# A change to a kernel

A Trainium2 kernel in raw Bass. Each change is traced through the code before it is run; then its result is given, and at the end why.

## The inputs

From the reference program:

~~~python
kernel_name = 'mk_xattn_ffn_d1_seqx_r8_f685d3'
~~~

The reference program's inputs, by name, type and shape:

~~~text
x: float32 [4, 256, 256]
ctx_512: float32 [4, 256, 64]
L0_xattn_Wq: float32 [64, 64]
L0_xattn_Wk: float32 [64, 64]
L0_xattn_gamma_raw: float32 []
L0_ffn_gate_w: float32 [8, 256]
L0_ffn_w1: float32 [8, 128, 256]
L0_ffn_w2: float32 [8, 256, 128]
L0_ffn_w3: float32 [8, 128, 256]
L0_ffn_ws1: float32 [128, 256]
L0_ffn_ws2: float32 [256, 128]
L0_ffn_ws3: float32 [128, 256]
~~~

## The kernel

This version passes the check below. Parts that the changes do not touch are left out, as marked.

~~~python
import concourse.bass as bass
from concourse import mybir
from contextlib import ExitStack
F32 = mybir.dt.float32
F32R = mybir.dt.float32r
I32 = mybir.dt.int32
ALU = mybir.AluOpType
ACT = mybir.ActivationFunctionType
AXIS = mybir.AxisListType
P = 128
B = 4
LAST = B - 1
N = 256
D = 256
DC = 64
HEADS = 4
T = N // P
KD = D // P
E = 8
INTER = 128
TOPK = int(N * 0.3)
SIM_SCALE = 1.0 / (float(DC // HEADS) ** 0.5 * HEADS)
LOWEST = -3.0e38
ROUNDS = (TOPK + 7) // 8
WINDOW = 16
AIM = TOPK - WINDOW // 2 - 1
FIRST_PIVOT = 0.6
DENSITY = 118.0
SECOND_STEP = 0.8
STEP = 0.5 / DENSITY
STEP2 = STEP * SECOND_STEP
BIAS = float(N - 2 * AIM)
FILL = 6
SLOTS = 1 + E // 2
HIT_COL = 128
def experts_of(slot):
    return [0] if slot == 0 else [2 * slot - 1, 2 * slot]
def attention_ffn(nc, x, ctxT, wqkT, gamma, gateT, w1t, w3t, w2t, ws1t, ws3t, ws2t, out):
    es = ExitStack()
    with es:
        def sb(name, shape, dt=F32):
            return es.enter_context(nc.sbuf_tensor(name, shape, dt))
        def pb(name):
            return es.enter_context(nc.psum_tensor(name, [P, 512], F32))
        def sem(name):
            return es.enter_context(nc.semaphore(name))
        gates = [nc.dram_tensor(f"gates_{b}", (2, P, T, E // 2), F32).ap() for b in range(B)]
# ... lines 48 to 62 left out
        plus_half = sb("plus_half", [P, T])
        above = sb("above", [P, T, WINDOW])
# ... lines 65 to 72 left out
        mv0 = [sb(f"mv0_{b}", [P, T, 2]) for b in range(B)]
        dev = [sb(f"dev_{b}", [P, T]) for b in range(B)]
        step = [sb(f"step_{b}", [P, T]) for b in range(B)]
# ... lines 76 to 78 left out
        neg_base = [sb(f"neg_base_{b}", [P, T]) for b in range(B)]
        pivot_base = [sb(f"pivot_base_{b}", [P, T]) for b in range(B)]
        pivot_part = [sb(f"pivot_part_{b}", [P, T]) for b in range(B)]
        var0 = [sb(f"var0_{b}", [P, T]) for b in range(B)]
        mean1 = sb("mean1", [P, T])
        neg_pivot = [[sb(f"neg_pivot_{b}_{i}", [P, T]) for i in range(2)] for b in range(B)]
        sides = [[sb(f"sides_{i}_{t}", [P, N]) for t in range(T)] for i in range(2)]
        balance = [[sb(f"balance_{b}_{i}", [P, T]) for i in range(2)] for b in range(B)]
        pivot = [sb(f"pivot_{b}", [P, T]) for b in range(B)]
        first_delta = sb("first_delta", [P, T])
        count = sb("count", [P, T])
        not_over = sb("not_over", [P, T])
        not_under = sb("not_under", [P, T])
        score_sum = sb("score_sum", [P, T])
        score_sq = sb("score_sq", [P, T])
        mean_sq = sb("mean_sq", [P, T])
        squares = [sb(f"squares{t}", [P, N]) for t in range(T)]
        over = sb("over", [P, T, N])
        near = sb("near", [P, T, WINDOW])
        hit = sb("hit", [P, T])
        hits = sb("hits", [1, 1], I32)
        kth_pick = sb("kth_pick", [P, T, WINDOW])
        kth = sb("kth", [P, T])
        sig = [sb(f"sig_{b}", [P, T, N]) for b in range(B)]
        masked = sb("masked", [P, T, N])
# ... lines 104 to 151 left out
        ps_first = [ps_c, ps_y]
# ... lines 153 to 161 left out
        dve_self = sem("dve_self")
# ... lines 163 to 166 left out
        above_ready = sem("above_ready")
# ... lines 168 to 179 left out
        first_sim = sem("first_sim")
        first_stats = sem("first_stats")
        sim_ready = sem("sim_ready")
        sim_copied = sem("sim_copied")
        tanh_ready = sem("tanh_ready")
        sig_ready = sem("sig_ready")
        sums_ready = sem("sums_ready")
        stats0_ready = sem("stats0_ready")
        dev0_ready = sem("dev0_ready")
        pivot0_ready = sem("pivot0_ready")
        balance0_ready = sem("balance0_ready")
        pivot1_ready = sem("pivot1_ready")
        part_ready = sem("part_ready")
        balance1_ready = sem("balance1_ready")
        pivot_ready = sem("pivot_ready")
        count_ready = sem("count_ready")
        kth_ready = sem("kth_ready")
        hit_ready = sem("hit_ready")
        hits_ready = sem("hits_ready")
        hits_taken = sem("hits_taken")
        fallback = [sem(f"fallback{b}") for b in range(B)]
# ... lines 201 to 203 left out
        masked_ready = sem("masked_ready")
# ... lines 205 to 234 left out
        def index(b, s):
            return SLOTS * b + s
        def gated(b, s):
            return 4 * b + s
        def width(s):
            return N * len(experts_of(s))
# ... lines 241 to 266 left out
            def store(b):
                sp.wait_ge(fin_ready, T * (b + 1))
                sp.dma_start(out[b].rearrange("(t p) d -> p t d", p=P), fin[b % 2][:, :, :]).then_inc(out_done, 16)
            def store_tile(b, t):
                sp.wait_ge(fin_ready, T * b + t + 1)
                sp.dma_start(out[b, t * P:(t + 1) * P, :], fin[b % 2][:, t, :]).then_inc(out_done, 16)
# ... lines 273 to 280 left out
        def _(pool):
            done = [0]
            def link(ins):
                done[0] += 1
                ins.then_inc(pool_self, 1)
                pool.wait_ge(pool_self, done[0])
            def lower_up(s, a):
                e = slice(experts_of(s)[0], experts_of(s)[-1] + 1)
                pool.wait_ge(up_hi_ready, 2 * s + a + 1)
                nc.gpsimd.tensor_tensor(up_lo[:, e, a], up_raw[:, e, a], up_hi[:, e, a].bitcast(F32),
                                        ALU.subtract).then_inc(up_lo_ready, 1)
            def lower_down(s):
                ps = experts_of(s)
                a, z_ = ps[0], ps[-1] + 1
                pool.wait_ge(dn_hi_ready, s + 1)
                nc.gpsimd.tensor_tensor(dn_lo[:, a:z_], dn_raw[:, a:z_], dn_hi[:, a:z_].bitcast(F32),
                                        ALU.subtract).then_inc(dn_lo_ready, 1)
            def lower_gate():
                pool.wait_ge(gate_hi, 1)
                nc.gpsimd.tensor_tensor(gate_r[:, :, 1, :], gate_sb[:, :, :], gate_r[:, :, 0, :].bitcast(F32),
                                        ALU.subtract).then_inc(gate_ready, 1)
            def norm1(b):
                pool.wait_ge(stats1_ready, b + 1)
                link(nc.gpsimd.tensor_scalar(var1[:, :], mv1[b][:, :, 1], 1e-5, None, ALU.add))
                link(nc.gpsimd.tensor_tensor(rs1[:, :], var1[:, :], minus_half[:, :], ALU.pow))
                if b == 0:
                    pool.wait_ge(gamma_ready, 1)
                link(nc.gpsimd.tensor_scalar(c1[:, :], rs1[:, :], g_rest[:, 0:1], None, ALU.mult))
                nc.gpsimd.tensor_scalar(sc1[b][:, :], c1[:, :], 1.0, None, ALU.add)
                link(nc.gpsimd.tensor_tensor(mc1[:, :], mv1[b][:, :, 0], c1[:, :], ALU.mult))
                nc.gpsimd.tensor_scalar(bi1[b][:, :], mc1[:, :], -1.0, None, ALU.mult).then_inc(scale1_ready, 1)
            def deviation0():
                pool.wait_ge(stats0_ready, 1)
                link(nc.gpsimd.tensor_tensor(dev[0][:, :], mv0[0][:, :, 1], plus_half[:, :], ALU.pow))
                nc.gpsimd.tensor_scalar(step[0][:, :], dev[0][:, :], 1.0 / DENSITY, None, ALU.mult).then_inc(dev0_ready, 1)
            def steps(b):
                if b == 1:
                    pool.wait_ge(sums_ready, 1)
                    link(nc.gpsimd.tensor_scalar(mean1[:, :], score_sum[:, :], 1.0 / N, None, ALU.mult))
                    link(nc.gpsimd.tensor_tensor(mean_sq[:, :], mean1[:, :], mean1[:, :], ALU.mult))
                    link(nc.gpsimd.tensor_tensor(var0[b][:, :], score_sq[:, :], mean_sq[:, :], ALU.subtract))
                    var, mean = var0[b][:, :], mean1[:, :]
                else:
                    pool.wait_ge(stats0_ready, b)
                    var, mean = mv0[b][:, :, 1], mv0[b][:, :, 0]
                link(nc.gpsimd.tensor_tensor(dev[b][:, :], var, plus_half[:, :], ALU.pow))
                for i, k in enumerate((-FIRST_PIVOT, -FIRST_PIVOT - STEP * BIAS, FIRST_PIVOT + (STEP + STEP2) * BIAS)):
                    nc.gpsimd.tensor_scalar(offset[b][i][:, :], dev[b][:, :], k, None, ALU.mult).then_inc(pool_self, 1)
                    done[0] += 1
                for k, dst in ((STEP, step[b]), (-STEP, neg_step[b]), (STEP2, step2[b])):
                    nc.gpsimd.tensor_scalar(dst[:, :], dev[b][:, :], k, None, ALU.mult)
                pool.wait_ge(pool_self, done[0])
                for i, (dst, op) in enumerate(((neg_pivot[b][0], ALU.subtract), (neg_base[b], ALU.subtract),
                                               (pivot_base[b], ALU.add))):
                    last = nc.gpsimd.tensor_tensor(dst[:, :], offset[b][i][:, :], mean, op)
                last.then_inc(pivot0_ready, 1)
            def find_hits(b):
                pool.wait_ge(count_ready, b + 1)
                nc.gpsimd.tensor_scalar(not_over[:, :], count[:, :], float(TOPK - 1), None, ALU.is_le)
                link(nc.gpsimd.tensor_scalar(not_under[:, :], count[:, :], float(TOPK - WINDOW), None, ALU.is_ge))
                if b >= 1:
                    pool.wait_ge(hits_ready, b)
                nc.gpsimd.tensor_tensor(hit[:, :], not_over[:, :], not_under[:, :], ALU.mult).then_inc(hit_ready, 1)
            def add_masked(b):
                pool.wait_ge(norm1_done, b + 1)
                pool.wait_ge(masked_ready, T * (b + 1))
                nc.gpsimd.tensor_tensor(base[:, :, :], ln1[:, :, :], masked[:, :, :],
                                        ALU.add).then_inc(base_ready, 1)
            def norm2(b):
                pool.wait_ge(stats2_ready, b + 1)
                link(nc.gpsimd.tensor_scalar(var2[:, :], mv2[:, :, 1], 1e-5, None, ALU.add))
                if b == 0:
                    nc.gpsimd.tensor_tensor(rs2[:, :], var2[:, :], minus_half[:, :], ALU.pow).then_inc(rs2_ready, 1)
                else:
                    link(nc.gpsimd.tensor_tensor(rs2[:, :], var2[:, :], minus_half[:, :], ALU.pow))
                    link(nc.gpsimd.tensor_tensor(mrs2[:, :], mv2[:, :, 0], rs2[:, :], ALU.mult))
                    nc.gpsimd.tensor_scalar(nb2[:, :], mrs2[:, :], -1.0, None, ALU.mult).then_inc(rs2_ready, 1)
            def gate(b, s):
                i, k = index(b, s), gated(b, s) - 1
                pool.wait_ge(prod_ready, i + 1)
                pool.wait_ge(weights_in[(s - 1) // 2], 16 * (b + 1))
                if k >= 2:
                    pool.wait_ge(glo_ready, k - 1)
                w = weights[(s - 1) // 2][:, :].rearrange("p (q t e) -> p e t q", q=P, t=T)
                e = 2 * ((s - 1) % 2)
                nc.gpsimd.tensor_tensor(gc[k % 2][:, :].rearrange("p (n t q) -> p n t q", n=2, t=T),
                                        prod[s][:, :].rearrange("p (n t q) -> p n t q", n=2, t=T),
                                        w[:, e:e + 2], ALU.mult).then_inc(gc_ready, 1)
            def make_ones():
                nc.gpsimd.memset(ones[:, :], 1.0).then_inc(ones_ready, 1)
            def make_halves():
                nc.gpsimd.memset(plus_half[:, :], 0.5).then_inc(pool_self, 1)
                nc.gpsimd.memset(minus_half[:, :], -0.5).then_inc(pool_self, 1)
                done[0] += 2
                pool.wait_ge(pool_self, done[0])
            def make_ident():
                nc.gpsimd.memset(ident[:, :], 0.0).then_inc(ident_ready, 1)
                pool.wait_ge(ident_ready, 1)
                nc.gpsimd.affine_select(out=ident[:, :], in_=ident[:, :], compare_op=ALU.not_equal, fill=1.0, base=0,
                                        pattern=[[-1, P]], channel_multiplier=1).then_inc(ident_ready, 1)
            def make_ranks():
                nc.gpsimd.iota(above[:, :, :], pattern=[[0, T], [-1, WINDOW]], base=TOPK - 1, channel_multiplier=0,
                               allow_small_or_imprecise_dtypes=True).then_inc(above_ready, 1)
            def make_routing_consts():
                nc.gpsimd.memset(lgx[:, :, :], LOWEST)
                nc.gpsimd.memset(take[:, :, :], LOWEST).then_inc(consts_ready, 1)
            make_ones()
            make_halves()
            make_ident()
            make_ranks()
            make_routing_consts()
            lower_gate()
            deviation0()
            norm1(0)
            find_hits(0)
            lower_up(0, 0)
            lower_up(0, 1)
            steps(1)
            lower_up(1, 0)
            lower_up(1, 1)
            lower_up(2, 0)
            lower_up(2, 1)
            norm2(0)
# ... lines 404 to 443 left out
        def _(act):
# ... lines 445 to 448 left out
            def upper_up(s, a):
                e = slice(experts_of(s)[0], experts_of(s)[-1] + 1)
                act.wait_ge(w_in[s], 48)
                nc.scalar.activation(up_hi[:, e, a], up_raw[:, e, a], ACT.Copy).then_inc(up_hi_ready, 1)
            def upper_down(s):
                ps = experts_of(s)
                a, z_ = ps[0], ps[-1] + 1
                act.wait_ge(w_in[s], 48)
                nc.scalar.activation(dn_hi[:, a:z_], dn_raw[:, a:z_], ACT.Copy).then_inc(dn_hi_ready, 1)
            def copy_q0():
                act.wait_ge(qk_ready, 1)
                nc.scalar.activation(qkT[0][0:DC, 0, :], ps_qk[0][0:DC, 0:N], ACT.Copy).then_inc(qk_copied, 1)
            def tanh_first():
                for t in range(T):
                    act.wait_ge(first_stats, t + 1)
                    last = nc.scalar.activation(sig[0][:, t, :], ps_first[t][:, 0:N], ACT.Tanh, scale=SIM_SCALE / 2)
                last.then_inc(tanh_ready, 1)
            def copy_qk(b):
                act.wait_ge(qk_ready, b + 1)
                for a in range(2):
                    nc.scalar.activation(qkT[b][0:DC, a, :], ps_qk[b][a * DC:(a + 1) * DC, 0:N], ACT.Copy)\
                        .then_inc(qk_copied, 1)
            def copy_scores(b):
                v = ps_sim[b][:, :].rearrange("p (t n) -> p t n", t=T)
                act.wait_ge(sim_ready, b)
                for t in range(T):
                    nc.scalar.activation(scores[b][:, t, :], v[:, t, :], ACT.Copy).then_inc(sim_copied, 1)
                nc.scalar.activation(sig[b][:, :, :], v, ACT.Tanh, scale=SIM_SCALE / 2).then_inc(tanh_ready, 1)
# ... lines 477 to 487 left out
            def sigmoid(b):
                act.wait_ge(tanh_ready, b + 1)
                if b == 0:
                    act.wait_ge(gamma_ready, 1)
                nc.scalar.activation(sig[b][:, :, :], sig[b][:, :, :], ACT.Identity, bias=g_quarter[:, 0:1],
                                     scale=g_quarter[:, 0:1]).then_inc(sig_ready, 1)
            def normed1(b):
                act.wait_ge(scale1_ready, b + 1)
# ... lines 496 to 504 left out
            def first_balance(b):
                act.wait_ge(pivot0_ready, b)
                if b >= 2:
                    act.wait_ge(balance0_ready, T * (b - 1))
                for t in range(T):
                    nc.scalar.activation(sides[0][t][:, :], scores[b][:, t, :], ACT.Sign,
                                         bias=neg_pivot[b][0][:, t:t + 1],
                                         accum_out=balance[b][0][:, t:t + 1]).then_inc(balance0_ready, 1)
            def second_balance(b):
                if b >= 2:
# ... lines 515 to 523 left out
                for t in range(T):
                    act.wait_ge(pivot1_ready, T * (b - 1) + t + 1)
                    nc.scalar.activation(sides[1][t][:, :], scores[b][:, t, :], ACT.Sign,
                                         bias=neg_pivot[b][1][:, t:t + 1],
                                         accum_out=balance[b][1][:, t:t + 1]).then_inc(balance1_ready, 1)
            def last_pivot(b):
                for t in range(T):
                    act.wait_ge(balance1_ready, T * (b - 1) + t + 1)
                    act.wait_ge(part_ready, T * (b - 1) + t + 1)
                    last = nc.scalar.activation(pivot[b][:, t:t + 1], balance[b][1][:, t:t + 1], ACT.Identity,
                                                bias=pivot_part[b][:, t:t + 1], scale=step2[b][:, t:t + 1])
                last.then_inc(pivot_ready, 1)
            def normed2(b):
                act.wait_ge(rs2_ready, b + 1)
                for t in range(T):
                    nc.scalar.activation(z[:, t, :], x1[b % 3][:, t, :], ACT.Identity, bias=nb2[:, t:t + 1],
                                         scale=rs2[:, t:t + 1]).then_inc(z_ready, 1)
            def high_z(b):
                act.wait_ge(zT_ready, b + 1)
                if b >= 2:
                    act.wait_ge(u_ready, index(b - 1, 0))
                    act.wait_ge(logits_ready, b - 1)
                nc.scalar.activation(z_hi[b % 2][:, :, :], ps_b[:, :].rearrange("p (k n) -> p k n", k=KD),
                                     ACT.Copy).then_inc(zhi_ready, 1)
            def silu(b, s):
                i, w = index(b, s), width(s)
                act.wait_ge(h_ready, i + 1)
                if i >= 2:
                    act.wait_ge(prod_ready, i - 1)
                nc.scalar.activation(sil[i % 2][:, :w], ps_h[i % 2][:, :w], ACT.Silu).then_inc(silu_ready, 1)
            def high_g(b, s):
# ... lines 555 to 561 left out
                src = gs if s == 0 else gc[(gated(b, s) - 1) % 2]
                nc.scalar.activation(g_hi[s][:, :], src[:, :], ACT.Copy).then_inc(ghi0_ready if s == 0 else ghi_ready, 1)
            def tanh_logits(b):
                act.wait_ge(lgd_ready, b + 1)
                if b >= 1:
                    act.wait_ge(exp_ready, b)
                nc.scalar.activation(th[:, :, :], lgd[:, :, :], ACT.Tanh, scale=0.5).then_inc(th_ready, 1)
            def tanh_gamma():
                act.wait_ge(gamma_in, 16)
                nc.scalar.activation(g_tanh[:, :], gamma_sb[:, :], ACT.Tanh, scale=0.5).then_inc(gamma_tanh, 1)
            def upper_gate():
                act.wait_ge(gate_in, 16)
                nc.scalar.activation(gate_r[:, :, 0, :], gate_sb[:, :, :], ACT.Copy).then_inc(gate_hi, 1)
            copy_q0()
            tanh_first()
            tanh_gamma()
            copy_qk(1)
            upper_gate()
            copy_qk(2)
            copy_qk(3)
            upper_up(0, 0)
            upper_up(0, 1)
            copy_scores_summed()
            upper_up(1, 0)
            upper_up(1, 1)
            sigmoid(0)
            normed1(0)
# ... lines 589 to 668 left out
        def _(dve):
            done = [0]
            near_mark = [0] * T
            def link(ins):
                done[0] += 1
                ins.then_inc(dve_self, 1)
                dve.wait_ge(dve_self, done[0])
            def stats(src, st, mv, ready):
                for t in range(T):
                    last = nc.vector.bn_stats(st[:, t, :], src[:, t, :])
                link(last)
                for t in range(T):
                    last = nc.vector.bn_aggr(mv[:, t, :], st[:, t, :])
                last.then_inc(ready, 1)
            def zero_rows():
                nc.vector.memset(wqk_sb[DC:P, :, :], 0.0)
                nc.vector.memset(ctx_sb[DC:P, 0:N], 0.0)
                nc.vector.memset(qkT[0][DC:P, :, :], 0.0).then_inc(rows_ready, 1)
                nc.vector.memset(ctx_sb[DC:P, N:], 0.0)
                for b in range(1, B):
                    last = nc.vector.memset(qkT[b][DC:P, :, :], 0.0)
                last.then_inc(rows_ready, 1)
            def norm1(b):
                dve.wait_ge(x_in[b], 16)
                stats(x_sb[:, b], st1[b], mv1[b], stats1_ready)
            def copy_k0():
                dve.wait_ge(qk_ready, 1)
                nc.vector.tensor_copy(qkT[0][0:DC, 1, :], ps_qk[0][DC:2 * DC, 0:N]).then_inc(k0_copied, 1)
            def first_score_stats():
                for t in range(T):
                    dve.wait_ge(first_sim, t + 1)
                    nc.vector.bn_stats(st0[0][:, t, :], ps_first[t][:, 0:N]).then_inc(first_stats, 1)
                dve.wait_ge(first_stats, T)
                for t in range(T):
                    last = nc.vector.bn_aggr(mv0[0][:, t, :], st0[0][:, t, :])
                last.then_inc(stats0_ready, 1)
            def score_stats(b):
                for t in range(T):
                    dve.wait_ge(sim_copied, T * (b - 1) + t + 1)
                    last = nc.vector.bn_stats(st0[b][:, t, :], scores[b][:, t, :])
                link(last)
                for t in range(T):
                    last = nc.vector.bn_aggr(mv0[b][:, t, :], st0[b][:, t, :])
                last.then_inc(stats0_ready, 1)
            def scores_of(b, t):
                return ps_first[t][:, 0:N] if b == 0 else scores[b][:, t, :]
            def over_of(b):
                bank = {0: None, 1: ps_y}.get(b, ps_b)
                return over[:, :, :] if b == 0 else bank[:, :].rearrange("p (t n) -> p t n", t=T)
            def count_over(b):
                for t in range(T):
                    last = nc.vector.tensor_scalar(over_of(b)[:, t, :], scores_of(b, t), pivot[b][:, t:t + 1], 0.0,
                                                   ALU.is_gt, ALU.add, accum_out=count[:, t:t + 1])
                return last
            def pivots0():
                dve.wait_ge(dev0_ready, 1)
                link(nc.vector.scalar_tensor_tensor(pivot[0][:, :], dev[0][:, :], FIRST_PIVOT, mv0[0][:, :, 0],
                                                    ALU.mult, ALU.add))
                dve.wait_ge(tanh_ready, 1)
                for aim_step in (1.0, SECOND_STEP):
                    link(count_over(0))
                    link(nc.vector.tensor_scalar(first_delta[:, :], count[:, :], float(AIM), aim_step,
                                                 ALU.subtract, ALU.mult))
                    link(nc.vector.tensor_tensor(first_delta[:, :], first_delta[:, :], step[0][:, :], ALU.mult))
                    link(nc.vector.tensor_tensor(pivot[0][:, :], pivot[0][:, :], first_delta[:, :], ALU.add))
            def count_above(b):
                if b >= 1:
                    dve.wait_ge(pivot_ready, b)
                    dve.wait_ge(hit_ready, b)
                if b == 1:
                    dve.wait_ge(masked_ready, T)
                if b >= 2:
                    dve.wait_ge(zlo_ready, b)
                count_over(b).then_inc(count_ready, 1)
            def drop_above(b):
                dve.wait_ge(count_ready, b + 1)
                for t in range(T):
                    nc.vector.scalar_tensor_tensor(left[:, t, :], over_of(b)[:, t, :], LOWEST, scores_of(b, t),
                                                   ALU.mult, ALU.add).then_inc(dve_self, 1)
                    done[0] += 1
                    near_mark[t] = done[0]
            def take_near(b, r):
                for t in range(T):
                    if r > 0:
                        dve.wait_ge(dve_self, near_mark[t])
                        nc.vector.match_replace(out=left[:, t, :], in_to_replace=near[:, t, 8 * r - 8:8 * r],
                                                in_values=left[:, t, :], imm_value=LOWEST).then_inc(dve_self, 1)
                        done[0] += 1
                        near_mark[t] = done[0]
                for t in range(T):
                    dve.wait_ge(dve_self, near_mark[t])
                    nc.vector.max(near[:, t, 8 * r:8 * r + 8], left[:, t, :]).then_inc(dve_self, 1)
                    done[0] += 1
                    near_mark[t] = done[0]
            def pick_kth(b):
                if b == 0:
                    dve.wait_ge(above_ready, 1)
                for t in range(T):
                    dve.wait_ge(dve_self, near_mark[t])
                    last = nc.vector.scalar_tensor_tensor(kth_pick[:, t, :], above[:, t, :], count[:, t:t + 1],
                                                          near[:, t, :], ALU.is_equal, ALU.mult,
                                                          accum_out=kth[:, t:t + 1])
                last.then_inc(kth_ready, 1)
                dve.wait_ge(kth_ready, b + 1)
            def read_hits(b):
                dve.wait_ge(hits_ready, b + 1)
                nc.vector.tensor_copy(hits[:, :], ps_a[0:1, HIT_COL:HIT_COL + 1]).then_inc(hits_taken, 1)
            def check_hits(b):
                dve.wait_ge(hits_taken, b + 1)
                all_hits = dve.value_load(hits[0:1, 0:1], min_val=0, max_val=N)
                with dve.If(all_hits < N):
                    n = 0
                    for t in range(T):
                        dve.wait_ge(dve_self, near_mark[t])
                        nc.vector.tensor_copy(left[:, t, :], scores_of(b, t)).then_inc(fallback[b], 1)
                        n += 1
                    for r in range(ROUNDS - 1):
                        for t in range(T):
                            dve.wait_ge(fallback[b], n - 1)
                            nc.vector.max(top8[:, t, :], left[:, t, :]).then_inc(fallback[b], 1)
                            n += 1
                        for t in range(T):
                            dve.wait_ge(fallback[b], n - 1)
                            nc.vector.match_replace(out=left[:, t, :], in_to_replace=top8[:, t, :],
                                                    in_values=left[:, t, :], imm_value=LOWEST)\
                                .then_inc(fallback[b], 1)
                            n += 1
                    nc.vector.memset(count[:, :], float(8 * (ROUNDS - 1))).then_inc(fallback[b], 1)
                    n += 1
                    dve.wait_ge(fallback[b], n)
                    for t in range(T):
                        nc.vector.max(near[:, t, 0:8], left[:, t, :]).then_inc(fallback[b], 1)
                        n += 1
                    dve.wait_ge(fallback[b], n)
            def mask(b):
                dve.wait_ge(sig_ready, b + 1)
                for t in range(T):
                    nc.vector.scalar_tensor_tensor(masked[:, t, :], scores_of(b, t), kth[:, t:t + 1],
                                                   sig[b][:, t, :], ALU.is_ge, ALU.mult).then_inc(masked_ready, 1)
            def add_masked0():
                dve.wait_ge(norm1_done, 1)
                dve.wait_ge(masked_ready, T)
                nc.vector.tensor_tensor(base[:, :, :], masked[:, :, :],
                                        ps_ln[:, :].rearrange("p (t n) -> p t n", t=T), ALU.add).then_inc(base_ready, 1)
            def residual1(b):
                dve.wait_ge(maskT_ready, b + 1)
                dve.wait_ge(base_ready, b + 1)
                nc.vector.tensor_tensor(x1[b % 3][:, :, :], base[:, :, :],
                                        ps_a[:, :].rearrange("p (t n) -> p t n", t=T), ALU.add).then_inc(x1_ready, 1)
                dve.wait_ge(x1_ready, b + 1)
                stats(x1[b % 3], st2, mv2, stats2_ready)
            def norm2_first():
                dve.wait_ge(rs2_ready, 1)
                dve.wait_ge(stats2_ready, 1)
                for t in range(T):
                    nc.vector.tensor_scalar(z[:, t, :], x1[0][:, t, :], mv2[:, t, 0:1], rs2[:, t:t + 1],
                                            ALU.subtract, ALU.mult).then_inc(z_ready, 1)
            def low_z(b):
                dve.wait_ge(zhi_ready, b + 1)
                nc.vector.tensor_tensor(z_lo[b % 2][:, :, :], ps_b[:, :].rearrange("p (k n) -> p k n", k=KD),
                                        z_hi[b % 2][:, :, :].bitcast(F32), ALU.subtract).then_inc(zlo_ready, 1)
            def route_a(b):
                if b == 0:
                    dve.wait_ge(consts_ready, 1)
                dve.wait_ge(logits_ready, b + 1)
                nc.vector.tensor_reduce(lgx[:, :, 0:E],
                                        ps_c[:, 0:T * 2 * E].rearrange("p (t a e) -> p t e a", t=T, a=2),
                                        axis=AXIS.X, op=ALU.add).then_inc(lgx_ready, 1)
                dve.wait_ge(lgx_ready, b + 1)
                for t in range(T):
# ... lines 839 to 842 left out
                nc.vector.tensor_tensor(lgd[:, :, :], lgx[:, :, 0:E], lg8[:, :, 0:1].broadcast_to([P, T, E]),
                                        ALU.subtract).then_inc(lgd_ready, 1)
                link(nc.vector.tensor_copy(take[:, :, 0:2], lg8[:, :, 0:2]))
                for t in range(T):
# ... lines 847 to 850 left out
            def route_b(b):
                dve.wait_ge(th_ready, b + 1)
                link(nc.vector.tensor_scalar(th_below[:, :, :], th[:, :, :], -1.0, 1.0, ALU.mult, ALU.add))
                link(nc.vector.reciprocal(th_below[:, :, :], th_below[:, :, :]))
                nc.vector.scalar_tensor_tensor(ex[:, :, :], th[:, :, :], 1.0, th_below[:, :, :],
                                               ALU.add, ALU.mult).then_inc(exp_ready, 1)
                dve.wait_ge(exp_ready, b + 1)
                nc.vector.tensor_reduce(exs[:, :], ex[:, :, :], axis=AXIS.X, op=ALU.add).then_inc(dve_self, 1)
                done[0] += 1
                nc.vector.tensor_tensor(exc[:, :, :], ex[:, :, :], chosen[:, :, :], ALU.mult)
                dve.wait_ge(dve_self, done[0])
                link(nc.vector.reciprocal(exr[:, :], exs[:, :]))
                if b >= 1:
                    dve.wait_ge(gates_out, 16 * b)
                nc.vector.tensor_tensor(comb[:, :, :, :].rearrange("p i t e -> p t i e"),
                                        exc[:, :, :].rearrange("p t (i e) -> p t i e", i=2),
                                        exr[:, :].unsqueeze(2).unsqueeze(3).broadcast_to([P, T, 2, E // 2]),
                                        ALU.mult).then_inc(comb_ready, 1)
            def gate_values(b, s):
                i, w = index(b, s), width(s)
                dve.wait_ge(silu_ready, i + 1)
                dve.wait_ge(u_ready, i + 1)
                if s == 0 and b >= 1:
                    dve.wait_ge(ghi0_ready, b)
                    dve.wait_ge(glo0_ready, b)
                elif b >= 1:
                    dve.wait_ge(gc_ready, gated(b - 1, s))
                dst = gs if s == 0 else prod[s]
                nc.vector.tensor_tensor(dst[:, :w], sil[i % 2][:, :w], ps_u[i % 2][:, :w],
                                        ALU.mult).then_inc(prod_ready, 1)
            def low_g(b, s):
                i = index(b, s)
                if s == 0:
                    dve.wait_ge(ghi0_ready, b + 1)
                else:
                    dve.wait_ge(ghi_ready, gated(b, s))
                if b >= 1:
                    dve.wait_ge(down_done, i - SLOTS + 1)
                src = gs if s == 0 else gc[(gated(b, s) - 1) % 2]
                nc.vector.tensor_tensor(g_lo[s][:, :], src[:, :], g_hi[s][:, :].bitcast(F32),
                                        ALU.subtract).then_inc(glo0_ready if s == 0 else glo_ready, 1)
            def residual2(b):
                dve.wait_ge(down_done, index(b + 1, 0))
                if b >= 2:
                    dve.wait_ge(out_done, 16 * (b - 1))
                nc.vector.tensor_tensor(fin[b % 2][:, :, :], x1[b % 3][:, :, :],
                                        ps_y[:, :].rearrange("p (t d) -> p t d", t=T), ALU.add).then_inc(fin_ready, T)
            def residual2_tile(b, t):
                dve.wait_ge(last_tile, t + 1)
                if t == 0:
                    dve.wait_ge(out_done, 16 * (b - 1))
                src = ps_a if t == 1 else ps_y
                nc.vector.tensor_tensor(fin[b % 2][:, t, :], x1[b % 3][:, t, :], src[:, t * D:(t + 1) * D],
                                        ALU.add).then_inc(fin_ready, 1)
            def gamma_parts():
                dve.wait_ge(gamma_tanh, 1)
                nc.vector.tensor_scalar(g_rest[:, :], g_tanh[:, :], -0.5, 0.5, ALU.mult, ALU.add)
                nc.vector.tensor_scalar(g_quarter[:, :], g_tanh[:, :], 0.125, 0.125, ALU.mult, ALU.add)\
                    .then_inc(gamma_ready, 1)
            zero_rows()
            copy_k0()
            first_score_stats()
            norm1(0)
            gamma_parts()
            pivots0()
            count_above(0)
            drop_above(0)
            take_near(0, 0)
            take_near(0, 1)
            read_hits(0)
            check_hits(0)
            pick_kth(0)
            mask(0)
            add_masked0()
            residual1(0)
            count_above(1)
            norm2_first()
            drop_above(1)
            low_z(0)
            take_near(1, 0)
            norm1(1)
            route_a(0)
            gate_values(0, 0)
            take_near(1, 1)
            score_stats(2)
            read_hits(1)
            check_hits(1)
            pick_kth(1)
            mask(1)
            gate_values(0, 1)
            route_b(0)
            low_g(0, 0)
            norm1(2)
            residual1(1)
            gate_values(0, 2)
            score_stats(3)
            norm1(3)
            gate_values(0, 3)
# ... lines 949 to 951 left out
            for b in range(1, LAST):
                low_g(b - 1, 2)
                gate_values(b, 0)
                route_a(b)
                count_above(b + 1)
                low_g(b - 1, 3)
                drop_above(b + 1)
                take_near(b + 1, 0)
                gate_values(b, 1)
                take_near(b + 1, 1)
                read_hits(b + 1)
                route_b(b)
                check_hits(b + 1)
                pick_kth(b + 1)
                mask(b + 1)
                low_g(b - 1, 4)
                gate_values(b, 2)
                low_g(b, 0)
                residual1(b + 1)
                gate_values(b, 3)
                low_z(b + 1)
                residual2(b - 1)
                low_g(b, 1)
                gate_values(b, 4)
# ... lines 976 to 994 left out
        def _(pe):
            def keep_warm(n):
                pe.wait_ge(ones_ready, 1)
                for _ in range(n):
                    nc.tensor.matmul(ps_u[1][:, 0:P], ones[:, :], ones[:, :], start=True, stop=True)
# ... lines 1000 to 1008 left out
            def similar0():
                pe.wait_ge(qk_copied, 1)
                pe.wait_ge(k0_copied, 1)
                for t in range(T):
                    nc.tensor.matmul(ps_first[t][:, 0:N], qkT[0][:, 0, t * P:(t + 1) * P], qkT[0][:, 1, :],
                                     start=True, stop=True).then_inc(first_sim, 1)
# ... lines 1015 to 1022 left out
            def sum_hits(b):
# ... lines 1024 to 1028 left out
                for t in range(T):
                    last = nc.tensor.matmul(ps_a[:, HIT_COL:HIT_COL + 1], ones[:, :], hit[:, t:t + 1],
                                            start=(t == 0), stop=(t == T - 1))
                last.then_inc(hits_ready, 1)
            def transpose_masked(b):
                if b == 0:
                    pe.wait_ge(ident_ready, 2)
                pe.wait_ge(hits_taken, b + 1)
                for t in range(T):
                    pe.wait_ge(masked_ready, T * b + t + 1)
                    for j in range(T):
                        last = nc.tensor.transpose(ps_a[:, j * N + t * P:j * N + (t + 1) * P],
                                                   masked[:, t, j * P:(j + 1) * P], ident[:, :])
                last.then_inc(maskT_ready, 1)
            def transpose_z(b):
                if b == 0:
                    pe.wait_ge(tanh_ready, 2)
                else:
                    pe.wait_ge(zlo_ready, b)
                for t in range(T):
# ... lines 1049 to 1053 left out
            def logits(b):
                if b == 0:
                    pe.wait_ge(gate_ready, 1)
                    pe.wait_ge(masked_ready, T)
                else:
                    pe.wait_ge(lgx_ready, b)
# ... lines 1060 to 1071 left out
            def up(b, s):
# ... lines 1073 to 1075 left out
                if i == 0:
                    pe.wait_ge(base_ready, 1)
                    pe.wait_ge(tanh_ready, 3)
                if i == 1:
                    pe.wait_ge(tanh_ready, 4)
                if i >= 2:
                    pe.wait_ge(silu_ready, i - 1)
# ... lines 1083 to 1124 left out
            def down(b, s):
                down_wait(b, s)
                for n, e in enumerate(experts_of(s)):
                    for t in range(T):
                        last = down_tile(b, s, n, e, t)
                last.then_inc(down_done, 1)
            def down_last():
                down_wait(LAST, SLOTS - 1)
                for t in range(T):
                    for n, e in enumerate(experts_of(SLOTS - 1)):
                        last = down_tile(LAST, SLOTS - 1, n, e, t)
                    last.then_inc(last_tile, 1)
# ... lines 1137 to 1188 left out
def kernel(**inputs):
# ... lines 1190 to 1193 left out
    def up_layout(w):
        e = w.shape[0]
        return w.transpose(2, 0, 1).reshape(KD, P, e, INTER).transpose(1, 2, 0, 3)
# ... lines 1197 to 1211 left out
    args = [nc.dram_tensor(k, v.shape, mybir.dt.from_np(v.dtype), kind="ExternalInput").ap()
            for k, v in arrays.items()]
    args.append(nc.dram_tensor("out_x", (B, N, D), F32, kind="ExternalOutput").ap())
# ... lines 1215 to 1218 left out
~~~

## The check

Each version is built for the chip and then run in the instruction-level simulator with its race detector on. The run must end, and the outputs must be finite and agree with the reference within bounds. A version can fail by a data race, a semaphore race, a deadlock, NaN or inf, wrong values, a read of memory that it has not written, or a refusal by the build. The simulator fills memory that was never written with NaN and refuses most reads of bytes that still belong to an earlier tile. The race detector takes semaphore waits and drains, with what follows from them, as order. Queue order serves between TensorE's matmuls and transposes, except in the row-tile case below; on another engine it does not order a compute instruction's write after an earlier compute instruction's read, whatever the distance. It also counts as data races, when nothing orders them, two engines on one PSUM bank and 32-partition quadrant, reads included; two matmuls from different row tiles of one tiling mode into one bank and quadrant; and two Pool instructions in which different Q7 cores both read or both write the same 16 partitions, the cores being counted from each operand's start partition. A wait on an engine's compute instruction covers its earlier compute instructions. Most reads of SBUF or PSUM bytes last written under another tensor's name are refused, padding included.

## Change 1, to the kernel above

~~~diff
--- before.py
+++ after.py
@@ -85,7 +85,22 @@
         sides = [[sb(f"sides_{i}_{t}", [P, N]) for t in range(T)] for i in range(2)]
         balance = [[sb(f"balance_{b}_{i}", [P, T]) for i in range(2)] for b in range(B)]
         pivot = [sb(f"pivot_{b}", [P, T]) for b in range(B)]
-        first_delta = sb("first_delta", [P, T])
+        aim0 = sb("aim0", [P, T])
+        aim1 = sb("aim1", [P, T])
+        part0 = sb("part0", [P, T])
+        scale_a = sb("scale_a", [P, T])
+        scale_b = sb("scale_b", [P, T])
+        shift_a = sb("shift_a", [P, T])
+        shift_b = sb("shift_b", [P, T])
+        step_a = sb("step_a", [P, T])
+        step_b = sb("step_b", [P, T])
+        shifted_a = sb("shifted_a", [P, T])
+        shifted_b = sb("shifted_b", [P, T])
+        from_a = sb("from_a", [P, T])
+        from_b = sb("from_b", [P, T])
+        lean = sb("lean", [P, 2])
+        lean_sides = [sb(f"lean_sides{i}", [P, N]) for i in range(2)]
+        looked = sb("looked", [P, 1])
         count = sb("count", [P, T])
         not_over = sb("not_over", [P, T])
         not_under = sb("not_under", [P, T])
@@ -186,6 +201,13 @@
         sums_ready = sem("sums_ready")
         stats0_ready = sem("stats0_ready")
         dev0_ready = sem("dev0_ready")
+        aim_ready = sem("aim_ready")
+        span_ready = sem("span_ready")
+        lean_ready = sem("lean_ready")
+        lean_aim_ready = sem("lean_aim_ready")
+        lean_part_ready = sem("lean_part_ready")
+        lean_pivot_ready = sem("lean_pivot_ready")
+        checked = sem("checked")
         pivot0_ready = sem("pivot0_ready")
         balance0_ready = sem("balance0_ready")
         pivot1_ready = sem("pivot1_ready")
@@ -311,8 +333,15 @@
                 nc.gpsimd.tensor_scalar(bi1[b][:, :], mc1[:, :], -1.0, None, ALU.mult).then_inc(scale1_ready, 1)
             def deviation0():
                 pool.wait_ge(stats0_ready, 1)
-                link(nc.gpsimd.tensor_tensor(dev[0][:, :], mv0[0][:, :, 1], plus_half[:, :], ALU.pow))
-                nc.gpsimd.tensor_scalar(step[0][:, :], dev[0][:, :], 1.0 / DENSITY, None, ALU.mult).then_inc(dev0_ready, 1)
+                nc.gpsimd.tensor_tensor(dev[0][:, :], mv0[0][:, :, 1], plus_half[:, :], ALU.pow).then_inc(dev0_ready, 1)
+            def spans0():
+                pool.wait_ge(dev0_ready, 1)
+                nc.gpsimd.tensor_tensor(step_a[:, :], dev[0][:, :], scale_a[:, :], ALU.mult)
+                nc.gpsimd.tensor_tensor(step_b[:, :], dev[0][:, :], scale_b[:, :], ALU.mult)
+                nc.gpsimd.tensor_tensor(shifted_a[:, :], dev[0][:, :], shift_a[:, :], ALU.mult)
+                link(nc.gpsimd.tensor_tensor(shifted_b[:, :], dev[0][:, :], shift_b[:, :], ALU.mult))
+                nc.gpsimd.tensor_tensor(from_a[:, :], shifted_a[:, :], mv0[0][:, :, 0], ALU.add)
+                nc.gpsimd.tensor_tensor(from_b[:, :], shifted_b[:, :], mv0[0][:, :, 0], ALU.add).then_inc(span_ready, 1)
             def steps(b):
                 if b == 1:
                     pool.wait_ge(sums_ready, 1)
@@ -344,6 +373,7 @@
             def add_masked(b):
                 pool.wait_ge(norm1_done, b + 1)
                 pool.wait_ge(masked_ready, T * (b + 1))
+                pool.wait_ge(checked, b + 1)
                 nc.gpsimd.tensor_tensor(base[:, :, :], ln1[:, :, :], masked[:, :, :],
                                         ALU.add).then_inc(base_ready, 1)
             def norm2(b):
@@ -373,6 +403,14 @@
                 nc.gpsimd.memset(minus_half[:, :], -0.5).then_inc(pool_self, 1)
                 done[0] += 2
                 pool.wait_ge(pool_self, done[0])
+            def make_spans():
+                for dst, counted, balanced in ((scale_a, 2 * STEP, -STEP), (scale_b, 2 * STEP2, -STEP2),
+                                               (shift_a, FIRST_PIVOT - 2 * STEP * AIM, FIRST_PIVOT + STEP * BIAS),
+                                               (shift_b, FIRST_PIVOT - 2 * (STEP + STEP2) * AIM,
+                                                FIRST_PIVOT + (STEP + STEP2) * BIAS)):
+                    nc.gpsimd.memset(dst[:, 0:1], counted)
+                    last = nc.gpsimd.memset(dst[:, 1:2], balanced)
+                link(last)
             def make_ident():
                 nc.gpsimd.memset(ident[:, :], 0.0).then_inc(ident_ready, 1)
                 pool.wait_ge(ident_ready, 1)
@@ -389,8 +427,10 @@
             make_ident()
             make_ranks()
             make_routing_consts()
+            make_spans()
             lower_gate()
             deviation0()
+            spans0()
             norm1(0)
             find_hits(0)
             lower_up(0, 0)
@@ -533,6 +573,25 @@
                     last = nc.scalar.activation(pivot[b][:, t:t + 1], balance[b][1][:, t:t + 1], ACT.Identity,
                                                 bias=pivot_part[b][:, t:t + 1], scale=step2[b][:, t:t + 1])
                 last.then_inc(pivot_ready, 1)
+            def lean_first():
+                act.wait_ge(aim_ready, 1)
+                nc.scalar.activation(lean_sides[0][:, :], ps_first[1][:, 0:N], ACT.Sign, bias=aim0[:, 1:2], scale=-1.0,
+                                     accum_out=lean[:, 0:1]).then_inc(lean_ready, 1)
+            def lean_second():
+                act.wait_ge(lean_ready, 1)
+                act.wait_ge(span_ready, 1)
+                nc.scalar.activation(aim1[:, 1:2], lean[:, 0:1], ACT.Identity, bias=from_a[:, 1:2],
+                                     scale=step_a[:, 1:2]).then_inc(lean_aim_ready, 1)
+                nc.scalar.activation(part0[:, 1:2], lean[:, 0:1], ACT.Identity, bias=from_b[:, 1:2],
+                                     scale=step_a[:, 1:2]).then_inc(lean_part_ready, 1)
+                act.wait_ge(lean_aim_ready, 1)
+                nc.scalar.activation(lean_sides[1][:, :], ps_first[1][:, 0:N], ACT.Sign, bias=aim1[:, 1:2], scale=-1.0,
+                                     accum_out=lean[:, 1:2]).then_inc(lean_ready, 1)
+            def lean_last():
+                act.wait_ge(lean_ready, 2)
+                act.wait_ge(lean_part_ready, 1)
+                nc.scalar.activation(pivot[0][:, 1:2], lean[:, 1:2], ACT.Identity, bias=part0[:, 1:2],
+                                     scale=step_b[:, 1:2]).then_inc(lean_pivot_ready, 1)
             def normed2(b):
                 act.wait_ge(rs2_ready, b + 1)
                 for t in range(T):
@@ -575,7 +634,10 @@
             copy_q0()
             tanh_first()
             tanh_gamma()
+            lean_first()
             copy_qk(1)
+            lean_second()
+            lean_last()
             upper_gate()
             copy_qk(2)
             copy_qk(3)
@@ -720,17 +782,33 @@
                     last = nc.vector.tensor_scalar(over_of(b)[:, t, :], scores_of(b, t), pivot[b][:, t:t + 1], 0.0,
                                                    ALU.is_gt, ALU.add, accum_out=count[:, t:t + 1])
                 return last
-            def pivots0():
+            def aims0():
                 dve.wait_ge(dev0_ready, 1)
-                link(nc.vector.scalar_tensor_tensor(pivot[0][:, :], dev[0][:, :], FIRST_PIVOT, mv0[0][:, :, 0],
-                                                    ALU.mult, ALU.add))
-                dve.wait_ge(tanh_ready, 1)
-                for aim_step in (1.0, SECOND_STEP):
-                    link(count_over(0))
-                    link(nc.vector.tensor_scalar(first_delta[:, :], count[:, :], float(AIM), aim_step,
-                                                 ALU.subtract, ALU.mult))
-                    link(nc.vector.tensor_tensor(first_delta[:, :], first_delta[:, :], step[0][:, :], ALU.mult))
-                    link(nc.vector.tensor_tensor(pivot[0][:, :], pivot[0][:, :], first_delta[:, :], ALU.add))
+                nc.vector.scalar_tensor_tensor(aim0[:, :], dev[0][:, :], FIRST_PIVOT, mv0[0][:, :, 0],
+                                               ALU.mult, ALU.add).then_inc(aim_ready, 1)
+            def count_first(t, at):
+                return nc.vector.tensor_scalar(over[:, t, :], scores_of(0, t), at[:, t:t + 1], 0.0,
+                                               ALU.is_gt, ALU.add, accum_out=count[:, t:t + 1])
+            def narrow0(i):
+                if i == 0:
+                    dve.wait_ge(aim_ready, 1)
+                    dve.wait_ge(tanh_ready, 1)
+                    link(count_first(0, aim0))
+                    dve.wait_ge(span_ready, 1)
+                    nc.vector.tensor_scalar(part0[:, 0:1], count[:, 0:1], step_a[:, 0:1], from_b[:, 0:1],
+                                            ALU.mult, ALU.add)
+                    link(nc.vector.tensor_scalar(aim1[:, 0:1], count[:, 0:1], step_a[:, 0:1], from_a[:, 0:1],
+                                                 ALU.mult, ALU.add))
+                else:
+                    link(count_first(0, aim1))
+                    link(nc.vector.tensor_scalar(pivot[0][:, 0:1], count[:, 0:1], step_b[:, 0:1], part0[:, 0:1],
+                                                 ALU.mult, ALU.add))
+            def count_last0(t):
+                if t == 1:
+                    dve.wait_ge(lean_pivot_ready, 1)
+                last = count_first(t, pivot[0])
+                if t == 1:
+                    last.then_inc(count_ready, 1)
             def count_above(b):
                 if b >= 1:
                     dve.wait_ge(pivot_ready, b)
@@ -760,26 +838,33 @@
                     nc.vector.max(near[:, t, 8 * r:8 * r + 8], left[:, t, :]).then_inc(dve_self, 1)
                     done[0] += 1
                     near_mark[t] = done[0]
-            def pick_kth(b):
-                if b == 0:
-                    dve.wait_ge(above_ready, 1)
-                for t in range(T):
-                    dve.wait_ge(dve_self, near_mark[t])
-                    last = nc.vector.scalar_tensor_tensor(kth_pick[:, t, :], above[:, t, :], count[:, t:t + 1],
-                                                          near[:, t, :], ALU.is_equal, ALU.mult,
-                                                          accum_out=kth[:, t:t + 1])
-                last.then_inc(kth_ready, 1)
-                dve.wait_ge(kth_ready, b + 1)
+            def pick_kth(t):
+                return nc.vector.scalar_tensor_tensor(kth_pick[:, t, :], above[:, t, :], count[:, t:t + 1],
+                                                      near[:, t, :], ALU.is_equal, ALU.mult,
+                                                      accum_out=kth[:, t:t + 1])
+            def mask(b, t):
+                return nc.vector.scalar_tensor_tensor(masked[:, t, :], scores_of(b, t), kth[:, t:t + 1],
+                                                      sig[b][:, t, :], ALU.is_ge, ALU.mult)
             def read_hits(b):
                 dve.wait_ge(hits_ready, b + 1)
                 nc.vector.tensor_copy(hits[:, :], ps_a[0:1, HIT_COL:HIT_COL + 1]).then_inc(hits_taken, 1)
-            def check_hits(b):
+            def select(b):
+                if b == 0:
+                    dve.wait_ge(above_ready, 1)
+                for t in range(T):
+                    dve.wait_ge(dve_self, near_mark[t])
+                    last = pick_kth(t)
+                last.then_inc(kth_ready, 1)
                 dve.wait_ge(hits_taken, b + 1)
                 all_hits = dve.value_load(hits[0:1, 0:1], min_val=0, max_val=N)
+                dve.wait_ge(kth_ready, b + 1)
+                dve.wait_ge(sig_ready, b + 1)
+                for t in range(T):
+                    mask(b, t).then_inc(masked_ready, 1)
                 with dve.If(all_hits < N):
                     n = 0
+                    dve.wait_ge(masked_ready, T * (b + 1))
                     for t in range(T):
-                        dve.wait_ge(dve_self, near_mark[t])
                         nc.vector.tensor_copy(left[:, t, :], scores_of(b, t)).then_inc(fallback[b], 1)
                         n += 1
                     for r in range(ROUNDS - 1):
@@ -800,11 +885,15 @@
                         nc.vector.max(near[:, t, 0:8], left[:, t, :]).then_inc(fallback[b], 1)
                         n += 1
                     dve.wait_ge(fallback[b], n)
-            def mask(b):
-                dve.wait_ge(sig_ready, b + 1)
-                for t in range(T):
-                    nc.vector.scalar_tensor_tensor(masked[:, t, :], scores_of(b, t), kth[:, t:t + 1],
-                                                   sig[b][:, t, :], ALU.is_ge, ALU.mult).then_inc(masked_ready, 1)
+                    for t in range(T):
+                        pick_kth(t).then_inc(fallback[b], 1)
+                        n += 1
+                    dve.wait_ge(fallback[b], n)
+                    for t in range(T):
+                        mask(b, t).then_inc(fallback[b], 1)
+                        n += 1
+                    dve.wait_ge(fallback[b], n)
+                nc.vector.memset(looked[:, :], 0.0).then_inc(checked, 1)
             def add_masked0():
                 dve.wait_ge(norm1_done, 1)
                 dve.wait_ge(masked_ready, T)
@@ -912,15 +1001,16 @@
             first_score_stats()
             norm1(0)
             gamma_parts()
-            pivots0()
-            count_above(0)
+            aims0()
+            narrow0(0)
+            narrow0(1)
+            count_last0(0)
+            count_last0(1)
             drop_above(0)
             take_near(0, 0)
             take_near(0, 1)
             read_hits(0)
-            check_hits(0)
-            pick_kth(0)
-            mask(0)
+            select(0)
             add_masked0()
             residual1(0)
             count_above(1)
@@ -934,9 +1024,7 @@
             take_near(1, 1)
             score_stats(2)
             read_hits(1)
-            check_hits(1)
-            pick_kth(1)
-            mask(1)
+            select(1)
             gate_values(0, 1)
             route_b(0)
             low_g(0, 0)
@@ -961,9 +1049,7 @@
                 take_near(b + 1, 1)
                 read_hits(b + 1)
                 route_b(b)
-                check_hits(b + 1)
-                pick_kth(b + 1)
-                mask(b + 1)
+                select(b + 1)
                 low_g(b - 1, 4)
                 gate_values(b, 2)
                 low_g(b, 0)
@@ -1036,6 +1122,7 @@
                 pe.wait_ge(hits_taken, b + 1)
                 for t in range(T):
                     pe.wait_ge(masked_ready, T * b + t + 1)
+                    pe.wait_ge(checked, b + 1)
                     for j in range(T):
                         last = nc.tensor.transpose(ps_a[:, j * N + t * P:j * N + (t + 1) * P],
                                                    masked[:, t, j * P:(j + 1) * P], ident[:, :])
~~~

### Trace

1. Diff by hunk.
 - Tensors: `first_delta` goes. New are `aim0`, `aim1`, `part0`, `scale_*`, `shift_*`, `step_*`, `shifted_*`, `from_*` [P,2], `lean`, `lean_sides` (two [P,256]) and `looked`.
 - Semaphores: `aim_ready`, `span_ready`, `lean_ready`, `lean_aim_ready`, `lean_part_ready`, `lean_pivot_ready` and `checked` are added.
 - Pool: `deviation0` now writes only `dev[0]`; `spans0` and `make_spans` are new; `add_masked` also waits `checked`.
 - Pool order: `make_spans`, `lower_gate`, `deviation0`, `spans0`.
 - ACT: `lean_first` and `lean_second` read `ps_first[1]` (ps_y), and `lean_second` and `lean_last` write column 1 of `aim1`, `part0` and `pivot[0]`.
 - ACT order: `tanh_gamma`, `lean_first`, `copy_qk(1)`, `lean_second`, `lean_last`, `upper_gate`.
 - DVE: `pivots0` becomes `aims0`, `narrow0`, `count_last0`; `select` merges picking, masking and the fallback; the call lists follow.
 - PE: `transpose_masked` also waits `checked`.

2. Space: the growth is two [P,256] F32 tensors (2 KiB per partition) plus small ones. The total cannot be formed from the printed lines, so no sum is made.

3. Arithmetic, row tile 0. The removed code gave aim1 = aim0 + (count - AIM)·dev/DENSITY. The new one is count·`step_a` + `from_a`, with `step_a` = 2·STEP·dev and 2·STEP = 1/118. `from_a` = mean + dev·(0.6 - 2·STEP·AIM). These agree. The second stage uses 2·STEP2 = 0.8/118 and `from_b` subtracts both AIM terms, so that agrees too.

4. Arithmetic, row tile 1. Sign(aim - score) summed gives N - 2·above, ties aside. Then (above - AIM)·2·STEP = (BIAS - lean)·STEP, since BIAS = N - 2·AIM. The constants `-STEP` and `FIRST_PIVOT + STEP * BIAS` match, and the second stage is the same with STEP2.

5. Do the spans exist before use? `make_spans` issues eight memsets and ends in `link(last)`; a wait on an engine's compute instruction covers its earlier compute instructions. `spans0` waits `dev0_ready` 1 before reading `dev[0]`, and `link(shifted_b)` covers `shifted_a` before the `from_*` adds. All operands lie in SBUF, which suits Pool, and span 128 partitions each, so the cores coincide.

6. Bank sharing. Can ACT and DVE meet on ps_y? DVE's `bn_stats` on `ps_first[1]` precedes `aim_ready` through `dve.wait_ge(first_stats, T)` and the chain of stats0, dev0 and aims0. DVE's next read there, `count_last0(1)`, follows `dve.wait_ge(lean_pivot_ready, 1)`, and `lean_last` waits `lean_ready` 2. On ps_c, `narrow0(0)` waits `tanh_ready` 1, behind both tanh reads. The Trainium skill's PSUM page makes simultaneous access by two engines to one bank and quadrant an error; these waits keep them apart.

7. Now the waits as a schedule. ACT runs `copy_q0`, `tanh_first`, `tanh_gamma`, then `lean_first`, whose first line is `act.wait_ge(aim_ready, 1)`. Who raises `aim_ready`? Only `aims0` on DVE, with `.then_inc(aim_ready, 1)`.

8. DVE reaches `aims0` after `zero_rows`, `copy_k0`, `first_score_stats`, `norm1(0)` and `gamma_parts`. `gamma_parts` waits `gamma_tanh` 1, raised by `tanh_gamma`, which precedes `lean_first` on ACT: that link is met. `aims0` itself then waits `dve.wait_ge(dev0_ready, 1)`.

9. `dev0_ready` is raised only in Pool's `deviation0`. Its wait `stats0_ready` 1 is met by `first_score_stats`. Pool's stream, however, is `make_spans()`, `lower_gate()`, `deviation0()`. `lower_gate` opens with `pool.wait_ge(gate_hi, 1)`, and Pool cannot pass that to reach `deviation0`.

10. Who raises `gate_hi`? `upper_gate` on ACT: `nc.scalar.activation(gate_r[:, :, 0, :], ...).then_inc(gate_hi, 1)`. ACT's printed order is `lean_first()`, `copy_qk(1)`, `lean_second()`, `lean_last()`, `upper_gate()`. The one printed call lies behind the wait on `aim_ready`. So `gate_hi` needs ACT past `lean_first`, which needs `aim_ready` from DVE, which needs `dev0_ready` from Pool, which needs `gate_hi`.

11. Could something break the cycle? In the version before, ACT between `tanh_gamma` and `upper_gate` had only `copy_qk(1)`, which waits `qk_ready` 2 from PE and nothing of Pool's `deviation0` visibly; so `gate_hi` came and the old order ran. Each engine's sequencer runs its waits in its own order, so `upper_gate` cannot overtake `lean_first`. No other printed line increments `gate_hi`, `dev0_ready` or `aim_ready`. The left-out `high_g`, `project` and others are not needed for the cycle, whose every line is printed. The semaphore values at the stop are `gate_hi` 0, `dev0_ready` 0, `aim_ready` 0, with `stats0_ready` 1 and `gamma_tanh` 1.

12. Remaining places, briefly. `select` takes `masked_ready` to T(b+1) and the fallback rewrites `masked` before the memset with `checked`. `transpose_masked` waits `checked` b+1, so PE reads the final bytes. `add_masked0` on DVE follows `select(0)` in order, and the fallback ends with `dve.wait_ge(fallback[b], n)`. The fallback rewrites `left` after `masked_ready`, whose producer follows the picks and their waits. Nothing here precedes the cycle.

13. Weighing: the cycle ACT `lean_first` → DVE `aims0` → Pool `lower_gate` → ACT `upper_gate` closes on every schedule and near the start of the kernel, before any doubtful access. No race was found earlier in the printed lines. The forecast is that the run stops with these engines waiting on each other.

Verdict before the run: it deadlocks (chance of passing: 3 in 100).

### Result

The version deadlocked.

~~~text
DeadlockException: Deadlock detected!
simulate(): machine quiescent with 40 timeline(s) still parked — deadlock:
  core 0 I-131: parked on SemWait { wait: SyncWait { sync_type: semaphore, id: 123, ant_name: Some("gate_hi"), wait_mode: sem_ge_imm, wait_value: Some(1), wait_reg: None }, receive_overhead_ns: 35 }
  core 0 I-1631: parked on SemWait { wait: SyncWait { sync_type: semaphore, id: 130, ant_name: Some("qk_copied"), wait_mode: sem_ge_imm, wait_value: Some(3), wait_reg: None }, receive_overhead_ns: 29 }
[cut]
~~~

## Trying a fix

Step 10 found this: I-131, parked on `gate_hi` at 1, is `lower_gate`; `qk_copied` at 3 lacks `copy_qk(1)`, stuck behind `lean_first`. The message is cut. Inserting `lean_first` before `upper_gate` set it off. Pool must produce `dev0_ready` and `span_ready` before waiting `gate_hi`.

~~~diff
--- before.py
+++ after.py
@@ -429,7 +429,7 @@
             make_routing_consts()
             make_spans()
-            lower_gate()
             deviation0()
             spans0()
+            lower_gate()
             norm1(0)
             find_hits(0)
~~~

`deviation0` now needs only `stats0_ready`, so `aims0`, `lean_first` and the two later lean calls can run, and `upper_gate` then releases `lower_gate`. Both `dev0_ready` and `span_ready` come before Pool's wait. No tensor or semaphore count changes. The build reached simulation, so space is no concern. The remaining risk is a race or wrong value later, in the reordered `select` or in the left-out PE lines. Chance of passing: 85 in 100.

The patched version passed the check.

The pass confirms that the ring is open and that no second fault showed in the check; the patched version was not run on a chip. The patch cures the fault and keeps the whole change. It leaves Pool's `norm1(0)` behind `lean_last`, through `lower_gate` and `upper_gate`. "Pool must produce" is too strong: calling `upper_gate()` before `lean_first()` would also break the ring, as its printed wait is on `gate_in`.

## Why change 1 failed

The rule comes from the code: each engine meets its waits in its own order, so a wait is safe only if its producer does not depend on something behind that wait. Before the change ACT waited for nothing from `deviation0` ahead of `upper_gate`, which protected the old Pool order. The Trainium skill's page on hangs lists unsatisfiable semaphore waits as a cause, so a chip would hang too (not run).

The trace in hindsight. The forecast was right, and steps 7 to 10 decided it; they hold. The patched version's pass shows that the reads of `ps_first[1]` in step 6 and the `checked` waits in step 12, which the deadlock had left untested, drew no complaint from the check. The trace named no second fault, and none appeared.

To carry over. When a change makes one engine wait early for a result from another, follow each producer's program order back to the waits issued before it, and check that none needs a later instruction of the engine now waiting.
